# A change to a kernel

A Trainium2 kernel in Tile. Each change is traced through the code before it is run; then its result is given, and at the end why.

## The inputs

From the reference program:

~~~python
kernel_name = 'mk_sandwich_d1_jaxref_r8_e9f66d'
~~~

The reference program's inputs, by name, type and shape:

~~~text
L0_attn_x: float32 [1, 2048, 256]
L0_attn_wq_codes: float32 [256, 2048]
L0_attn_wq_scales: float32 [8, 2048]
L0_attn_bq: float32 [2048]
L0_attn_wk_codes: float32 [256, 2048]
L0_attn_wk_scales: float32 [8, 2048]
L0_attn_bk: float32 [2048]
L0_attn_wv_codes: float32 [256, 2048]
L0_attn_wv_scales: float32 [8, 2048]
L0_attn_bv: float32 [2048]
L0_attn_wo_codes: float32 [2048, 256]
L0_attn_wo_scales: float32 [64, 256]
L0_attn_bo: float32 [256]
L0_ffn_Wr: float32 [256, 8]
L0_ffn_Wg: float32 [8, 256, 176]
L0_ffn_Wu: float32 [8, 256, 176]
L0_ffn_Wd: float32 [8, 176, 256]
~~~

## The kernel

This version passes the check below. Parts that the changes do not touch are left out, as marked.

~~~python
from contextlib import ExitStack
import concourse.bass as bass
import concourse.tile as tile
from concourse import bass_isa, mybir
from concourse.masks import make_identity
from concourse._compat import with_exitstack
F32 = mybir.dt.float32
F32R = mybir.dt.float32r
BF = mybir.dt.bfloat16
HP = mybir.dt.float16
I32 = mybir.dt.int32
U32 = mybir.dt.uint32
AF = mybir.ActivationFunctionType
ALU = mybir.AluOpType
AX = mybir.AxisListType
PSUM = bass.MemoryType.PSUM
DRAM = bass.MemoryType.DRAM
S = 2048
D = 256
NH = 16
F = NH * 128
NT = S // 128
E = 8
I = 176
EI = E * I
NCH = EI // 128
EPS = 1e-5
ISQ = 1.0 / 128.0 ** 0.5
XS = 1024.0
PS = 16384.0
POOL_COLS = 512
@with_exitstack
def sandwich(
    ctx: ExitStack,
    tc: tile.TileContext,
    x: bass.AP,
# ... lines 37 to 46 left out
    wo_scales: bass.AP,
    bo: bass.AP,
    wr: bass.AP,
    wg: bass.AP,
    wu: bass.AP,
    wd: bass.AP,
    sel8: bass.AP,
    out: bass.AP,
):
    nc = tc.nc
    const = ctx.enter_context(tc.tile_pool(name="const", bufs=1))
    dram = ctx.enter_context(tc.tile_pool(name="dram", bufs=1, space=DRAM))
    ot_d = [dram.tile([128, 2, NH, 2, 256], HP, name=f"ot_d{b}") for b in range(4)]
    nhalf = const.tile([128, 4], F32)
    nc.gpsimd.memset(nhalf, -0.5)
    bT = const.tile([128, 3, NH], F32)
    bqs = const.tile([128, 2, NH], F32)
    sig = const.tile([128, 4, 3], F32)
    ssc = const.tile([128, 2], F32)
    sgv = const.tile([128, 1], F32)
    def rstd_of(mv, n, pool):
        v = pool.tile([128, n], F32, name="ln_v")
        nc.vector.tensor_scalar(v, mv[:, :, 1], EPS, None, ALU.add)
        r = pool.tile([128, n], F32, name="ln_r")
        nc.gpsimd.tensor_tensor(r, v, nhalf[:, :n], ALU.pow)
        return r
    manual = ctx.enter_context(tc.manual_schedule())
    ident = const.tile([128, 128], F32)
    iota8 = const.tile([128, 8], F32)
    one3 = const.tile([3, 128], F32)
    bvT = bT[:, 2]
    bv3 = const.tile([128, NH, 3], BF)
    rst = const.tile([128, 2, E], F32)
    rw = const.tile([128, 2, 2, E], F32R)
    res = const.tile([128, 2, NH], F32)
    def tail_consts(i):
        if i == 0:
            nc.sync.dma_start(out=rst, in_=wr.rearrange("(kc p) e -> p kc e", p=128))
            nc.gpsimd.iota(iota8, [[1, 8]], base=0, channel_multiplier=0,
                           allow_small_or_imprecise_dtypes=True)
        else:
            nc.gpsimd.tensor_copy(bv3[:, :, 0], bvT)
            nc.gpsimd.tensor_tensor(res[:, 0], bvT, bv3[:, :, 0], ALU.subtract)
            nc.gpsimd.tensor_copy(bv3[:, :, 1], res[:, 0])
            nc.gpsimd.tensor_tensor(res[:, 1], res[:, 0], bv3[:, :, 1], ALU.subtract)
            nc.gpsimd.tensor_copy(bv3[:, :, 2], res[:, 1])
            nc.gpsimd.tensor_copy(rw[:, 0], rst)
            nc.gpsimd.tensor_tensor(rw[:, 1], rst, rw[:, 0].bitcast(F32), ALU.subtract)
    small = ctx.enter_context(tc.tile_pool(name="small", bufs=4))
    proj_ctx = ExitStack()
    xpool = proj_ctx.enter_context(tc.tile_pool(name="xT", bufs=1, side="right"))
    xnT = xpool.tile([128, NT, 4, 128], HP)
    wpool = proj_ctx.enter_context(tc.tile_pool(name="w", bufs=2, side="right"))
    stage = proj_ctx.enter_context(tc.tile_pool(name="stage", bufs=1, side="right"))
    W = {}
    raw = {}
    def load_w(p, which, piece):
        codes, scales = {
            "q": (wq_codes, wq_scales),
            "k": (wk_codes, wk_scales),
            "v": (wv_codes, wv_scales),
        }[which]
        cols = bass.ts(p, 256)
        if piece == 0:
            raw[(p, which)] = (
                stage.tile([128, 2, 256], F32, name="st_s"),
                stage.tile([128, 2, 256], F32, name="st_c"),
            )
        sc, cd = raw[(p, which)]
# ... lines 116 to 121 left out
        else:
            kc = piece - 4
            nc.gpsimd.dma_start(out=cd[:, kc], in_=codes[bass.ts(kc, 128), cols])
    def weight_steps(h, t):
        if h % 2 == 1:
            v_at, p = 3, (h + 3) // 2
        else:
            v_at, p = None, h // 2 + 1
        if p >= NH // 2:
            return
        if h == 0:
            plan = {
                1: ("v", (0, 1, 2)), 2: ("v", (3, 4, 5)), 14: ("q", (0, 1, 2)),
                15: ("q", (3, 4, 5)),
            }
            plan.update({6 + i: ("k", (i,)) for i in range(6)})
            done = {5: "v", 13: "k"}
        elif v_at is None:
            plan = {i: ("k", (i,)) for i in range(6)}
            plan.update({8 + i: ("q", (i,)) for i in range(6)})
            done = {7: "k", 15: "q"}
        else:
            plan = {v_at + i: ("v", (i,)) for i in range(6)}
            done = {v_at + 7: "v"}
        if h == 1 and t == 1:
            dequant(1, "q")
        if t in plan:
            which, pieces = plan[t]
            for i in pieces:
                load_w(p, which, i)
        if t in done:
            dequant(p, done[t])
    IX = {"q": 0, "k": 1, "v": 2}
    def scale_s(which):
        f = sig[:, 2, IX[which] : IX[which] + 1]
        ps, sc, cd = raw[(0, which)]
        nc.scalar.activation(sc, ps, AF.Copy, scale=f)
        raw[(0, which)] = (sc, cd)
    def dequant(p, which):
        sc, cd = raw.pop((p, which))
        f = sig[:, 2, IX[which] : IX[which] + 1]
        if p > 0:
            nc.gpsimd.tensor_scalar(sc, sc, f, 1.0, ALU.mult, ALU.mult)
        w = wpool.tile([128, 2, 256], BF, name="w" + which)
        nc.gpsimd.tensor_tensor(w, cd, sc, ALU.mult)
        W[(p, which)] = w
    psA = ctx.enter_context(tc.tile_pool(name="psA", bufs=1, space=PSUM))
    psS = ctx.enter_context(tc.tile_pool(name="psS", bufs=3, space=PSUM))
    def s_pair():
        return psS.tile([128, 2, 512], F32, name="s", tag="s", bufs=3)
    kqv = ctx.enter_context(tc.tile_pool(name="kqv", bufs=2))
    soft_ctx, pt_ctx = ExitStack(), ExitStack()
    K = {}
    Q = {}
    V = {}
    pending = []
    def flush():
        while pending:
            pending.pop(0)()
    def proj_psum(tag):
        if tag == "s":
            return s_pair()[:, 0]
        return psA.tile([128, 512], F32, name="pj", tag=tag)
    def proj_qk(which, h, b, tag="pj", wide=None):
        w = W[(h // 2, which)]
        bias = bqs[:, IX[which], h : h + 1]
        ps = proj_psum(tag)
        col = bass.ts(h % 2, 128)
        n = 0
        for kc in range(2):
            for hl in range(2):
                nc.tensor.matmul(
                    ps, w[:, kc, col], xnT[:, 4 * b : 4 * b + 4, hl * 2 + kc, :],
                    start=(n == 0), stop=(n == 3),
                )
                n += 1
        t = kqv.tile([128, 2, 512], HP, name=which + "T", bufs=8 if which == "k" else 2)
        if wide is None:
            nc.scalar.activation(t[:, 0, :], ps, AF.Identity, bias=bias)
            pending.append(lambda: nc.vector.scalar_tensor_tensor(
                t[:, 1, :], ps, bias, t[:, 0, :], ALU.add, ALU.subtract
            ))
        else:
            t32 = wide.tile([128, 512], F32, name="t32")
            nc.scalar.activation(t32, ps, AF.Identity, bias=bias)
            nc.gpsimd.tensor_copy(t[:, 0, :], t32)
            nc.gpsimd.tensor_tensor(t[:, 1, :], t32, t[:, 0, :], ALU.subtract)
        (Q if which == "q" else K)[(h, b)] = t
    def proj_v(p, t0, n, tag="pj", wide=None):
        w = W[(p, "v")]
        ps = proj_psum(tag)
        for j in range(n):
            i = 0
            for kc in range(2):
                for hl in range(2):
                    nc.tensor.matmul(
                        ps[:, bass.ts(j, 256)], xnT[:, t0 + j, hl * 2 + kc, :],
                        w[:, kc, :], start=(i == 0), stop=(i == 3),
                    )
                    i += 1
        if t0 % 4 == 0:
            V[(p, t0 // 4)] = kqv.tile([128, 2, 4, 256], HP, name="v", bufs=8)
        v = V[(p, t0 // 4)]
        sl = slice(t0 % 4, t0 % 4 + n)
        psv = ps[:, : n * 256].rearrange("p (t d) -> p t d", d=256)
        if wide is None:
            nc.scalar.copy(v[:, 0, sl, :], psv)
            pending.append(lambda: nc.vector.tensor_tensor(
                v[:, 1, sl, :], psv, v[:, 0, sl, :], ALU.subtract
            ))
        else:
            t32 = wide.tile([128, 512], F32, name="t32")[:, : n * 256].rearrange(
                "p (t d) -> p t d", d=256
            )
            nc.scalar.copy(t32, psv)
            nc.gpsimd.tensor_copy(v[:, 0, sl, :], t32)
            nc.gpsimd.tensor_tensor(v[:, 1, sl, :], t32, v[:, 0, sl, :], ALU.subtract)
    with tc.tile_pool(name="start", bufs=4) as st:
        xv = x.rearrange("b (c p t) d -> p (b c) t d", p=128, t=4)
        xts = [st.tile([128, 4, D], F32, name="xt") for c in range(4)]
        s8 = st.tile([8, 2, 128], F32, bufs=1)
        smax = st.tile([128, 3, 128], F32, bufs=1)
        b48 = st.tile([48, 128], F32, bufs=1)
        sc8 = st.tile([8, 3, 256], F32, bufs=1)
# ... lines 246 to 257 left out
        for i, (which, codes, scales) in enumerate(
            (("k", wk_codes, wk_scales), ("q", wq_codes, wq_scales), ("v", wv_codes, wv_scales))
        ):
            nc.gpsimd.dma_start(out=sc8[:, i], in_=scales[:, 0:256])
            cd = st.tile([128, 2, 256], F32, name="cd0", bufs=3)
# ... lines 263 to 268 left out
        def scale_bcast(which, ps):
            i, cd = cds[which]
            for kc in range(2):
                nc.tensor.matmul(
                    ps[:, bass.ts(kc, 256)], s8[:, kc], sc8[:, i], start=True, stop=True
                )
            sc = st.tile([128, 2, 256], F32, name="sc0", bufs=3)
            raw[(0, which)] = (ps.rearrange("p (k n) -> p k n", k=2), sc, cd)
        sm = st.tile([128, 8], F32, bufs=1)
        t3 = st.tile([3, 6], F32, bufs=1)
        sgp = {}
        def sig_bias():
            ps = psA.tile([128, 512], F32, name="bps", tag="pj")
            nc.tensor.transpose(ps[:, :48], b48, ident[:48, :48])
            sgp["b"] = ps
        def sig_local():
            ps = sgp["b"][:, :48].rearrange("p (i h) -> p i h", i=3)
            nc.vector.tensor_reduce(
                sm[:, 3:5], ps[:, 0:2], AX.X, ALU.max, apply_absolute_value=True
            )
            nc.vector.scalar_tensor_tensor(
                sm[:, 0:2], sm[:, 3:5], 1.0 / XS, sm[:, 0:2], ALU.mult, ALU.max
            )
            nc.vector.tensor_copy(bT, ps)
        def sig_rows():
            ps = psA.tile([128, 512], F32, name="smt", tag="pj")
            nc.tensor.transpose(ps[:3, :128], sm[:, 0:3], ident)
            sgp["t"] = ps
        def sig_pow():
            nc.vector.tensor_reduce(t3[:, 0:1], sgp["t"][:3, :128], AX.X, ALU.max)
            nc.vector.tensor_scalar(t3[:, 1:2], t3[:, 0:1], 1e-30, None, ALU.max)
            nc.vector.tensor_scalar(
                t3.bitcast(I32)[:, 2:3], t3.bitcast(I32)[:, 1:2], 0x7F800000, None,
                ALU.bitwise_and,
            )
            nc.vector.tensor_scalar(t3[:, 3:6], ident[:3, :3], t3[:, 2:3], None, ALU.mult)
            ps = psA.tile([128, 512], F32, name="sgb", tag="pj")
            nc.tensor.matmul(ps[:, :3], one3, t3[:, 3:6], start=True, stop=True)
            sgp["s"] = ps
        def sig_all():
            nc.vector.tensor_scalar(sig[:, 0], sgp["s"][:, :3], 0.125, None, ALU.mult)
            nc.vector.reciprocal(sig[:, 1], sig[:, 0])
            nc.vector.tensor_scalar(sig[:, 2], sig[:, 1], 1.0 / XS, None, ALU.mult)
        def sig_rest():
            for i in range(2):
                nc.vector.tensor_scalar(
                    bqs[:, i], bT[:, i], sig[:, 1, i : i + 1], None, ALU.mult
                )
            nc.vector.scalar_tensor_tensor(
                ssc[:, 0:1], sig[:, 0, 0:1], ISQ, sig[:, 0, 1:2], ALU.mult, ALU.mult
            )
            nc.vector.tensor_scalar(ssc[:, 1:2], ssc[:, 0:1], -1.0, None, ALU.mult)
        mvs, rs, nbs, xns, xps = {}, {}, {}, {}, {}
        def ln0_stats(c, between=None):
            mvs[c] = st.tile([128, 4, 2], F32, name="mv")
            bs = st.tile([128, 4, 6], F32, name="bs")
# ... lines 325 to 330 left out
            v = st.tile([128, 4], F32, name="v0")
# ... lines 332 to 334 left out
            rs[c] = st.tile([128, 4], F32, name="r0")
            nc.gpsimd.tensor_tensor(rs[c], v, nhalf, ALU.pow)
        def ln0_nb(c):
            nbs[c] = st.tile([128, 4], F32, name="nb0")
            nc.vector.scalar_tensor_tensor(
                nbs[c], mvs[c][:, :, 0], -1.0, rs[c], ALU.mult, ALU.mult
            )
        def ln0_norm(c, eng):
            xns[c] = st.tile([128, 4, D], F32, name="xn", bufs=4)
# ... lines 344 to 355 left out
        def ln0_tr(c):
            xps[c] = s_pair()
            for t in range(4):
                for kc in range(2):
                    nc.tensor.transpose(
                        xps[c][:, kc, bass.ts(t, 128)], xns[c][:, t, bass.ts(kc, 128)], ident
                    )
        def xn_part(c, hl):
            return xnT[:, 4 * c : 4 * c + 4, 2 * hl : 2 * hl + 2, :].rearrange(
                "p t k q -> p k t q"
            )
        def ln0_high(c):
            nc.scalar.copy(
                xn_part(c, 0), xps[c].rearrange("p k (t q) -> p k t q", q=128)
            )
        def ln0_low(c):
            nc.vector.tensor_tensor(
                xn_part(c, 1), xps[c].rearrange("p k (t q) -> p k t q", q=128),
                xn_part(c, 0), ALU.subtract,
            )
# ... lines 376 to 390 left out
        scale_bcast("v", psA.tile([128, 512], F32, name="scv", tag="pv"))
# ... lines 392 to 422 left out
    pt = pt_ctx.enter_context(tc.tile_pool(name="pt", bufs=2, reuse_waits="tile"))
    soft = soft_ctx.enter_context(tc.tile_pool(name="soft", bufs=2, reuse_waits="tile"))
    PT, PTL = {}, {}
    def scores_half(h, t, half, m):
        q = Q[(h, t // 4)]
        qc = bass.ts(t % 4, 128)
# ... lines 429 to 437 left out
        return s
    def negmax(m):
        nc.vector.tensor_scalar(
            m[:, 2:3], m[:, 0:1], m[:, 1:2], ssc[:, 1:2], ALU.max, ALU.mult
        )
    def softmax(pair, m):
        p = soft.tile([128, S], F32, name="p")
        for i, s in enumerate(pair):
            nc.scalar.activation(
                p[:, bass.ts(i, 1024)], s,
                AF.Exp, bias=m[:, 2:3], scale=ssc[:, 0:1], accum_out=m[:, 3 + i : 4 + i],
            )
        return p
    def recip(m):
        nc.vector.tensor_scalar(
            m[:, 5:6], m[:, 3:4], m[:, 4:5], 1.0 / PS, ALU.add, ALU.mult
        )
        nc.vector.reciprocal(m[:, 6:7], m[:, 5:6])
    def high_part(h, t, m, p):
        ph = soft.tile([128, S], HP, name="ph", bufs=3)
        nc.scalar.activation(ph, p, AF.Copy, scale=m[:, 6:7])
        if t % 4 == 0:
            PT[(h, t // 4)] = pt.tile([128, 4, 16, 128], HP, name="pth")
        nc.sync.dma_start_transpose(
            out=PT[(h, t // 4)][:, t % 4], in_=ph
        )
        return ph
    LOW = {}
    def low_half(half, h, t, m, p, ph):
        if half == 0:
            LOW[(h, t)] = soft.tile([128, S], HP, name="pl")
# ... lines 469 to 473 left out
        if half == 1:
            if t % 4 == 0:
                PTL[(h, t // 4)] = pt.tile([128, 4, 16, 128], HP, name="ptl")
            nc.sync.dma_start_transpose(
                out=PTL[(h, t // 4)][:, t % 4], in_=LOW.pop((h, t))
            )
    pvps = {}
    def halves(t):
        return t.rearrange("p (f q) -> p f q", f=2)
    PV_ORDER = [(c, i) for c in range(16) for i in (0, 1)]
    PV_ORDER += [(c, 2) for c in range(16)]
    def pv_part(h, b, e):
        if e == 0:
            pvps[(h, b)] = psA.tile([128, 512], F32, name="pv")
        ps = pvps[(h, b)]
        dc = bass.ts(h % 2, 128)
        for n in range(6 * e, 6 * e + 6):
            c, i = PV_ORDER[n]
            d = (PTL if i == 2 else PT)[(h, b)]
            nc.tensor.matmul(
                ps, V[(h // 2, c // 4)][:, i % 2, c % 4, dc], d[:, :, c, :],
                start=(n == 0), stop=(n == 47),
            )
        if e == 7:
            if (h, b) == (NH - 1, 3):
                o = kqv.tile([128, 2, 2, 256], HP, name="o_last", tag="v", bufs=8)
                ps2 = halves(ps)
                nc.scalar.activation(o[:, :, 0, :], ps2, AF.Copy, scale=1.0 / PS)
                nc.vector.scalar_tensor_tensor(
                    o[:, :, 1, :], ps2, 1.0 / PS, o[:, :, 0, :], ALU.mult, ALU.subtract
                )
            else:
                o = soft.tile([128, 2, 2, 256], HP, name="o", bufs=1)
                t32 = soft.tile([128, 512], F32, name="t32")
                nc.scalar.activation(t32, ps, AF.Copy, scale=1.0 / PS)
                nc.gpsimd.tensor_copy(o[:, :, 0, :], halves(t32))
                nc.gpsimd.tensor_tensor(
                    o[:, :, 1, :], halves(t32), o[:, :, 0, :], ALU.subtract
                )
            nc.gpsimd.dma_start(
                out=ot_d[b][:, :, h].rearrange("p f l q -> p f (l q)"),
                in_=o.rearrange("p f l q -> p f (l q)"),
            )
    QK = {0: ("q", 0, 1), 2: ("k", 1, 0), 4: ("q", 0, 2), 6: ("k", 1, 1),
          8: ("q", 0, 3), 10: ("k", 1, 2), 12: ("q", 1, 0), 14: ("k", 1, 3)}
    def fill(h, t):
        p = h // 2
        if h == 0 and t < 6:
            proj_v(0, 4 + 2 * t, 2, "pv")
        if t in QK:
            kind, dh, b = QK[t]
            if h + dh < NH:
                proj_qk(kind, h + dh, b, wide=soft)
        elif h % 2 == 0:
            if t in (3, 5) and h > 0:
                proj_v(p, 12 + (t - 3) // 2, 1, wide=soft)
            elif t == 7 and h > 0:
                proj_v(p, 14, 2, wide=soft)
            elif t >= 9 and p + 1 < NH // 2:
                proj_v(p + 1, (t - 9) // 2, 1, wide=soft)
        elif p + 1 < NH // 2:
            proj_v(p + 1, 4 + t // 2, 1, wide=soft)
    def pv_unit(u):
        n, e = divmod(u - PVLAG, 8)
        if 0 <= n < 4 * NH:
            pv_part(n // 4, n % 4, e)
    wo = []
    so = wo_scales.rearrange("(h b) n -> b h n", b=4)
    co = wo_codes.rearrange("(h p) n -> p h n", p=128)
    wo_raw = {}
    def load_wo_part(j, part):
        hs = slice(2 * j, 2 * j + 2)
        if part == 0:
            wo_raw[j] = (
                stage.tile([128, 2, D], F32, name="wos", tag="st_s"),
                stage.tile([128, 2, D], F32, name="woc", tag="st_c"),
            )
        sc, cd = wo_raw[j]
        if part < 2:
            for b in (2 * part, 2 * part + 1):
                nc.gpsimd.dma_start(
                    out=sc[32 * b : 32 * b + 32],
                    in_=so[b : b + 1, hs].to_broadcast([32, 2, D]),
                )
        else:
            nc.gpsimd.dma_start(out=cd, in_=co[:, hs])
    def load_wo(j, pool, tags, bufs):
        hs = slice(2 * j, 2 * j + 2)
        sc = pool.tile([128, 2, D], F32, name="wos", tag=tags[0], bufs=bufs)
        for b in range(4):
            nc.scalar.dma_start(
                out=sc[32 * b : 32 * b + 32],
                in_=so[b : b + 1, hs].to_broadcast([32, 2, D]),
            )
        cd = pool.tile([128, 2, D], F32, name="woc", tag=tags[1], bufs=bufs)
        nc.sync.dma_start(out=cd, in_=co[:, hs])
        wo_raw[j] = (sc, cd)
    def dequant_wo(j):
        sc, cd = wo_raw.pop(j)
        if j % 4 == 0:
            wo.append(kqv.tile([128, 8, D], BF, name="wo", tag="v", bufs=8))
        hs = slice(2 * (j % 4), 2 * (j % 4) + 2)
        nc.gpsimd.tensor_tensor(wo[j // 4][:, hs], cd, sc, ALU.mult)
    def bias_row():
        pb = psA.tile([128, 512], F32, name="pb", tag="pj")
        for h in range(NH):
            nc.tensor.matmul(
                pb[:3, :D], bv3[:, h, :], wo[h // 8][:, h % 8, :],
                start=(h == 0), stop=(h == NH - 1),
            )
        b3 = small.tile([3, D], F32, name="b3", bufs=1)
        nc.scalar.copy(b3, pb[:3, :D])
        return b3
    def bias_row2(b3):
        pb2 = psA.tile([128, 512], F32, name="pb2", tag="pj")
        nc.tensor.matmul(pb2[:, :D], one3, b3, start=True, stop=True)
        nc.vector.tensor_tensor(crow, pb2[:, :D], crow, ALU.add)
    def split_piece(dst, stg, on_pool):
        nc.scalar.copy(dst[0], stg)
        eng = nc.gpsimd if on_pool else nc.vector
        eng.tensor_tensor(dst[1], stg, dst[0].bitcast(F32), ALU.subtract)
    gu_raw = {}
    def load_gu(src, i, pool, tag, bufs, eng=None):
        kc, eh = divmod(i, 2)
        stg = pool.tile([128, 4, I], F32, name="gu_raw", tag=tag, bufs=bufs)
        (eng or nc.sync).dma_start(
            out=stg,
            in_=src.rearrange("e (kc p) i -> kc p e i", p=128)[kc][:, 4 * eh : 4 * eh + 4],
        )
        return stg
    def split_gu(dst, i, stg, on_pool):
        kc, eh = divmod(i, 2)
        cs = slice(64 * eh, 64 * eh + 64)
        split_piece(
            (dst[:, 0, kc, :, cs], dst[:, 1, kc, :, cs]),
            stg.rearrange("p e i -> p (e i)").rearrange("p (r c) -> p c r", c=NCH), on_pool,
        )
    OIN = {}
    def load_oi(b, half, j, tag="kT"):
        oi = kqv.tile(
            [128, 4, 2, 256], HP, name="oi", tag=tag, bufs={"kT": 8, "v": 8}[tag]
        )
        nc.sync.dma_start(
            out=oi.rearrange("p h l q -> p (h l q)"),
            in_=ot_d[b][:, half, 4 * j : 4 * j + 4].rearrange("p h l q -> p (h l q)"),
        )
        OIN[(b, half, j)] = oi
    PVLAG = 13
    NS = NH * NT
    prev = None
    gw, crow = None, None
    gst = {}
    WO_LOAD = (0, 2, 4, 6, 8)
    WG_LOAD = (7, 9, 10, 11)
    def late(t):
        nonlocal gw, crow
        if t in WO_LOAD:
            load_wo(3 + WO_LOAD.index(t), kqv, ("kT", "kT"), 8)
        if t - 1 in WO_LOAD:
            dequant_wo(3 + WO_LOAD.index(t - 1))
        if t == 13:
            bias_row2(gst.pop("b3"))
        if t == 12:
            gst["b3"] = bias_row()
        if t == 9:
            proj_ctx.close()
            rp = ctx.enter_context(tc.tile_pool(name="gw", bufs=1, side="right"))
            gw = rp.tile([128, 2, 2, NCH, 128], F32R)
            crow = rp.tile([128, D], F32)
            nc.sync.dma_start(out=crow, in_=bo.partition_broadcast(128))
        if 10 <= t < 14:
            split_gu(gw, t - 10, gst.pop(t - 10), True)
        if t in WG_LOAD:
            i = WG_LOAD.index(t)
            gst[i] = load_gu(wg, i, kqv, "kT", 8)
        if t == 9:
            load_oi(0, 1, 0, "v")
        if 11 <= t < 15:
            load_oi(0, 0, t - 11)
    X1 = {}
    XV = x.rearrange("b (c p t) d -> p (b c) t d", p=128, t=4)
    defer = False
    prev2 = None
    for g in range(NS + 2):
        h, t = divmod(g, NT)
        live = g < NS
        if live:
            m = small.tile([128, 8], F32, name="m", bufs=6)
            s0 = scores_half(h, t, 0, m)
            if g == 0:
                proj_v(0, 0, 2)
                proj_v(0, 2, 2, "pv")
        if g == NS:
            load_oi(0, 1, 1)
            load_oi(0, 1, 2)
            load_oi(0, 1, 3)
        if prev is not None:
            recip(prev[2])
        if prev2 is not None:
            low_half(1, *prev2)
        flush()
        if defer:
            pv_unit(2 * g - 1)
            defer = False
        pv_unit(2 * g)
        if prev is not None:
            prev = (*prev, high_part(*prev))
        if live:
            s1 = scores_half(h, t, 1, m)
            negmax(m)
            p = softmax((s0, s1), m)
        if prev is not None:
            low_half(0, *prev)
        prev2 = prev
        first = live and (2 * g + 1 - PVLAG) % 8 == 0
        if not first:
            pv_unit(2 * g + 1)
        if live:
            fill(h, t)
        if first and h == NH - 1:
            defer = True
        elif first:
            pv_unit(2 * g + 1)
        if live:
            prev = (h, t, m, p)
        else:
            prev = None
        if live:
            weight_steps(h, t)
        if h == 0 and t in (8, 9):
            tail_consts(t - 8)
        if h == NH - 2 and t in (8, 12):
            dequant_wo(t // 4 - 2)
        if h == NH - 1 and t == 0:
            dequant_wo(2)
        if h == NH - 2 and t >= 4 and t % 4 < 3:
            load_wo_part(t // 4 - 1, t % 4)
        if h == NH - 1:
            late(t)
        if g == NS:
            X1[0] = kqv.tile([128, 4, D], F32, name="x1_0", tag="kT", bufs=8)
            nc.sync.dma_start(out=X1[0], in_=XV[:, 0])
    UEND = 2 * (NS + 2)
    AT, MV, XT, CT = {}, {}, {}, {}
    OPS = {}
    def aux_psum(shape, dtype, name, tag):
        if tag == "s":
            return psS.tile(shape, dtype, name=name + "_s", tag="s", bufs=3)
        return psA.tile(shape, dtype, name=name, tag=tag)
    def op_mm(b, half, js, tag="pj"):
        if js[0] == 0:
            if half == 0:
                AT[b] = uwp.tile([128, 4, D], F32, name="at", bufs=2)
                MV[b] = small.tile([128, 4, 2], F32, name="mv")
            OPS[(b, half)] = aux_psum([128, 2, D], F32, "op", tag)
        ps = OPS[(b, half)]
        for j in js:
            oi = OIN.pop((b, half, j))
            for t in range(2):
                for hh in range(4):
                    for hl in range(2):
                        nc.tensor.matmul(
                            ps[:, t], oi[:, hh, hl, bass.ts(t, 128)],
                            wo[j // 2][:, 4 * (j % 2) + hh, :],
                            start=(j == 0 and t == 0 and hh == 0 and hl == 0),
                            stop=(j == 3 and t == 1 and hh == 3 and hl == 1),
                        )
        if js[-1] == 3:
            at = AT[b]
            tt = slice(2 * half, 2 * half + 2)
            nc.vector.scalar_tensor_tensor(
                at[:, tt], ps, sig[:, 0, 2:3],
                crow.unsqueeze(1).to_broadcast([128, 2, D]), ALU.mult, ALU.add,
            )
            stats(at, MV[b], 2 * half, 2 * half + 2)
    def op_pass(b, half, tag="pj"):
        op_mm(b, half, (0, 1, 2, 3), tag)
    def stats(src, mv, t0, t1):
        bs = small.tile([128, 4, 6], F32, name="bs")
        for t in range(t0, t1):
            nc.vector.bn_stats(bs[:, t], src[:, t, :])
        for t in range(t0, t1):
            nc.vector.bn_aggr(mv[:, t, :], bs[:, t])
    def norm(dst, src, mv, r):
        for t in range(4):
            nc.vector.tensor_scalar(
                dst[:, t, :], src[:, t, :], mv[:, t, 0:1], r[:, t : t + 1],
                ALU.subtract, ALU.mult,
            )
    R1, R2, MV2 = {}, {}, {}
    def ln_a(b):
        R1[b] = rstd_of(MV[b], 4, small)
    def ln_b1(b):
        norm(AT[b], AT[b], MV[b], R1[b])
        nc.vector.tensor_tensor(X1[b], AT[b], X1[b], ALU.add)
    def ln_b2(b):
        MV2[b] = small.tile([128, 4, 2], F32, name="mv2")
        stats(X1[b], MV2[b], 0, 4)
        R2[b] = rstd_of(MV2[b], 4, small)
    def ln_c(b):
        norm(AT[b], X1[b], MV2[b], R2[b])
    def tr(b, kc, tag="pj"):
        xn = AT[b]
        if kc == 0 and b == 0:
            XT[b] = [
                kqv.tile([128, 2, 512], F32R, name="xT0", tag="v", bufs=8)
                for _ in range(2)
            ]
        elif kc == 0:
            xt = tl.tile([128, 2, 2, 512], F32R, name="xT", bufs=2)
            XT[b] = [xt[:, 0], xt[:, 1]]
        xh, xl = XT[b]
        ps = aux_psum([128, 512], F32, "trp", tag)
        for t in range(4):
            nc.tensor.transpose(ps[:, bass.ts(t, 128)], xn[:, t, bass.ts(kc, 128)], ident)
        nc.scalar.copy(xh[:, kc], ps)
        nc.vector.tensor_tensor(xl[:, kc], ps, xh[:, kc].bitcast(F32), ALU.subtract)
    LGT, LG, CW = {}, {}, {}
    def router_a(b, tag="pj"):
        xT = XT[b]
        ps = aux_psum([8, 512], F32, "rp", tag)
        n = 0
        for kc in range(2):
            for a, w in ((0, 0), (1, 0), (0, 1)):
                nc.tensor.matmul(
                    ps, rw[:, w, kc, :], xT[a][:, kc, :], start=(n == 0), stop=(n == 5)
                )
                n += 1
        if b == 0:
            LGT[b] = kqv.tile([8, 512], F32, name="lgT0", tag="v", bufs=8)
        else:
            LGT[b] = tl.tile([8, 512], F32, name="lgT", tag="sg", bufs=3)
        nc.scalar.copy(LGT[b], ps)
    def router_b(b, tag="pj"):
        ps = aux_psum([128, 4, 8], F32, "lgp", tag)
        for t in range(4):
            nc.tensor.transpose(ps[:, t], LGT[b][:, bass.ts(t, 128)], ident[:8, :8])
        lg = small.tile([128, 4, 8], F32, name="lg", bufs=1)
        nc.vector.tensor_copy(lg, ps)
        mx = small.tile([128, 4, 8], F32, name="mx", bufs=1)
        ix = small.tile([128, 4, 8], U32, name="ix", bufs=1)
        for t in range(4):
            nc.vector.max(mx[:, t, :], lg[:, t, :])
        for t in range(4):
            nc.vector.max_index(ix[:, t, :], mx[:, t, :], lg[:, t, :])
        d12 = small.tile([128, 4, 2], F32, name="d12", bufs=1)
        nc.vector.tensor_tensor(d12[:, :, 0], mx[:, :, 0], mx[:, :, 1], ALU.subtract)
        nc.vector.tensor_tensor(d12[:, :, 1], mx[:, :, 1], mx[:, :, 0], ALU.subtract)
        w12 = small.tile([128, 4, 2], F32, name="w12", bufs=1)
        nc.scalar.activation(w12, d12, AF.Sigmoid)
        ixf = small.tile([128, 4, 2], F32, name="ixf", bufs=1)
        nc.vector.tensor_copy(ixf, ix[:, :, 0:2])
        LG[b] = (ixf, w12)
    def router_c(b):
        ixf, w12 = LG.pop(b)
        cw = small.tile([128, 2, 4, 8], F32, name="cw", bufs=1)
        sh = [128, 2, 4, 8]
        io = iota8.unsqueeze(1).unsqueeze(1).to_broadcast(sh)
        nc.vector.tensor_tensor(
            cw, io, ixf.rearrange("p t j -> p j t").unsqueeze(3).to_broadcast(sh),
            ALU.is_equal,
        )
        nc.vector.tensor_tensor(
            cw, cw, w12.rearrange("p t j -> p j t").unsqueeze(3).to_broadcast(sh), ALU.mult
        )
        cx = tl.tile([128, 4, 8, 16], F32, name="cx", tag="sg", bufs=3)
        sx = [128, 4, 8, 16]
        nc.vector.tensor_tensor(
            cx, cw[:, 0].unsqueeze(3).to_broadcast(sx), cw[:, 1].unsqueeze(3).to_broadcast(sx),
            ALU.add,
        )
        CW[b] = cx
    CU = {}
    def router_d(b, tag="pj"):
        cx = CW.pop(b)
        pc = aux_psum([128, 512], F32, "pct", tag)
        for t in range(4):
            nc.tensor.transpose(
                pc[:, bass.ts(t, 128)], cx[:, t].rearrange("p e r -> p (e r)"), ident
            )
        CU[b] = tl.tile([128, 512], F32, name="cu", bufs=2)
        nc.scalar.copy(CU[b], pc)
    HS, DPS = {}, {}
    def gate_up(b, c):
        xT = XT[b]
        ps = psS.tile([128, 2, 512], F32, name="gup", tag="s", bufs=3)
# ... lines 860 to 868 left out
        sg = tl.tile([128, 512], F32, name="sg", bufs=3)
        cu = CU[b]
        cg = tl.tile([128, 512], F32, name="cg", bufs=2)
        hh = tl.tile([128, 2, 512], F32R, name="hh", bufs=3)
        ends = b == 3 and c >= NCH - 2
        parts = 2 if b == 3 and c == NCH - 1 else 1
        def low(f):
            fs = bass.ts(f, 512 // parts)
            nc.scalar.copy(hh[:, 0, fs], sg[:, fs])
            (nc.vector if ends else nc.gpsimd).tensor_tensor(
                hh[:, 1, fs], sg[:, fs], hh[:, 0, fs].bitcast(F32), ALU.subtract
            )
# ... lines 881 to 890 left out
    def down(b, c):
        hh = HS.pop((b, c))
        if c == 0:
            two = psS.tile([128, 4, D], F32, name="dps", tag="s", bufs=3)
            one = psA.tile([128, 2, D], F32, name="dpa", tag="pj") if b == 3 else two
# ... lines 896 to 905 left out
    YT = {}
    def fin0(b):
        y = kqv.tile([128, 4, D], F32, name="y", tag="v", bufs=8)
        nc.scalar.copy(y, DPS.pop(b)[1])
        YT[b] = y
    MV3, R3 = {}, {}
    def fin1(b):
        MV3[b] = small.tile([128, 4, 2], F32, name="mv3")
        stats(YT[b], MV3[b], 0, 4)
        R3[b] = rstd_of(MV3[b], 4, small)
    def fin2(b):
        y = YT[b]
        norm(y, y, MV3[b], R3[b])
        nc.vector.tensor_tensor(y, y, X1[b], ALU.add)
        nc.sync.dma_start(
            out=OV[:, b], in_=y
        )
    def loads(b, n=8):
        for i in range(n):
            load_oi(b, i // 4, i % 4)
    def fin_last(b):
        y = kqv.tile([128, 4, D], F32, name="y", tag="v", bufs=8)
        mv = small.tile([128, 4, 2], F32, name="mv3")
        r = []
        for half, dps in enumerate(DPS[b]):
            t0 = 2 * half
            stats(dps, mv, t0, t0 + 2)
            r.append(rstd_of(mv[:, t0 : t0 + 2], 2, small))
        nb = small.tile([128, 2], F32, name="nb", bufs=1)
        for t in range(2):
            nc.vector.tensor_scalar(
                y[:, t, :], DPS[b][0][:, t, :], mv[:, t, 0:1], r[0][:, t : t + 1],
                ALU.subtract, ALU.mult,
            )
        nc.vector.scalar_tensor_tensor(
            nb, mv[:, 2:4, 0], -1.0, r[1], ALU.mult, ALU.mult
        )
        for t in range(2):
# ... lines 944 to 946 left out
            )
        for half in range(2):
            ts_ = slice(2 * half, 2 * half + 2)
            nc.vector.tensor_tensor(y[:, ts_], y[:, ts_], X1[b][:, ts_], ALU.add)
            nc.sync.dma_start(out=OV[:, b, ts_], in_=y[:, ts_])
    OV = out.rearrange("b (c p t) d -> p (b c) t d", p=128, t=4)
    pv_unit(UEND)
    soft_ctx.close()
    nc.scalar.activation(sgv, ssc[:, 0:1], AF.Sigmoid)
    uwp = ctx.enter_context(tc.tile_pool(name="uw", bufs=1, side="right", reuse_waits="tile"))
    ust = [load_gu(wu, i, uwp, "raw", 2) for i in range(2)]
    uw = uwp.tile([128, 2, 2, NCH, 128], F32R)
    for j in range(4):
        load_oi(1, 0, j)
    op_pass(0, 0, "s")
    op_pass(0, 1, "s")
    ln_a(0)
    ln_b1(0)
    ln_b2(0)
    pv_unit(UEND + 1)
    pv_unit(UEND + 2)
    pv_unit(UEND + 3)
    pv_unit(UEND + 4)
    op_mm(1, 0, (0, 1), "s")
    pv_unit(UEND + 5)
    pv_unit(UEND + 6)
    pv_unit(UEND + 7)
    ln_c(0)
    for i in range(2):
        split_gu(uw, i, ust[i], True)
        ust.append(load_gu(wu, i + 2, uwp, "raw", 2))
    for j in range(4):
        load_oi(1, 1, j)
    tr(0, 0, "s")
    tr(0, 1, "s")
    pv_unit(UEND + 8)
    router_a(0, "s")
    op_mm(1, 0, (2,), "s")
    router_b(0, "s")
    for i in range(2, 4):
        split_gu(uw, i, ust[i], True)
    pt_ctx.close()
    tl = ctx.enter_context(tc.tile_pool(name="tl", bufs=1, reuse_waits="tile"))
    dw = tl.tile([128, 2, NCH, D], F32R)
    dsrc = wd.rearrange("e i d -> (e i) d").rearrange("(p c) d -> p c d", c=NCH)
    def load_d(c0):
        stg = uwp.tile([128, 4, D], F32, name="draw", tag="raw", bufs=2)
        c1 = min(c0 + 4, NCH)
        nc.sync.dma_start(out=stg[:, : c1 - c0], in_=dsrc[:, c0:c1])
        return stg, c0, c1
    def split_d(stg, c0, c1):
        split_piece((dw[:, 0, c0:c1], dw[:, 1, c0:c1]), stg[:, : c1 - c0], True)
    def load_x1(b):
        if b == 1:
            X1[b] = kqv.tile([128, 4, D], F32, name="x1_1", tag="v", bufs=8)
        else:
            X1[b] = tl.tile([128, 4, D], F32, name=f"x1_{b}")
        nc.sync.dma_start(out=X1[b], in_=XV[:, b])
    load_x1(1)
    d0 = load_d(0)
    router_c(0)
    op_mm(1, 0, (3,), "s")
    router_d(0, "s")
    d1 = load_d(4)
    split_d(*d0)
    split_d(*d1)
    op_mm(1, 1, (0, 1, 2, 3), "s")
    ln_a(1)
    d2 = load_d(8)
    PREP = {
# ... lines 1017 to 1024 left out
    PREP2 = {
        5: [lambda b: op_pass(b, 0)],
        7: [lambda b: op_pass(b, 1)],
        8: [ln_a],
        9: [ln_b1],
        10: [ln_b2],
    }
    FIRST = {
        0: [lambda: ln_b1(1)],
        1: [lambda: ln_b2(1)],
        2: [lambda: ln_c(1), lambda: split_d(*d2), lambda: load_x1(2)],
        3: [lambda: op_pass(2, 0, "pv")],
        5: [lambda: tr(1, 0), lambda: op_pass(2, 1, "pv"), lambda: loads(3, 7)],
        6: [lambda: tr(1, 1)],
        7: [lambda: router_a(1)],
# ... lines 1040 to 1043 left out
    FIN = {2: fin1, 3: fin2}
    loads(2)
    for q in range(4 * NCH + 2):
        b, c = divmod(q, NCH)
        if b < 4:
            gate_up(b, c)
        if q >= 2:
            pb, pc_ = divmod(q - 2, NCH)
            down(pb, pc_)
            if pc_ == NCH - 1 and pb < 3:
                fin0(pb)
        if b == 0:
            for f in FIRST.get(c, []):
                f()
        elif b < 3:
# ... lines 1059 to 1069 left out
_INS = [
# ... lines 1071 to 1076 left out
def kernel(**inputs):
# ... lines 1078 to 1082 left out
    def add(name, a):
        a = np.ascontiguousarray(a)
        arrays[name] = a
        args.append(
            nc.dram_tensor(name, a.shape, mybir.dt.from_np(a.dtype), kind="ExternalInput").ap()
        )
# ... lines 1089 to 1095 left out
    args.append(nc.dram_tensor("out_0", (1, S, D), F32, kind="ExternalOutput").ap())
# ... lines 1097 to 1101 left out
~~~

## The check

Each version is built for the chip and then run in the instruction-level simulator with its race detector on. The run must end, and the outputs must be finite and agree with the reference within bounds. A version can fail by a data race, a semaphore race, a deadlock, NaN or inf, wrong values, a read of memory that it has not written, or a refusal by the build. The simulator fills memory that was never written with NaN and refuses most reads of bytes that still belong to an earlier tile. Tile gives a tile its slot at its first write; tiles of one tag take their slots in the order in which the code first writes them, while other ready work may be reordered; a deadlock over slots is found when the kernel is built.

## Change 1, to the kernel above

~~~diff
--- before.py
+++ after.py
@@ -57,6 +57,7 @@
     const = ctx.enter_context(tc.tile_pool(name="const", bufs=1))
     dram = ctx.enter_context(tc.tile_pool(name="dram", bufs=1, space=DRAM))
     ot_d = [dram.tile([128, 2, NH, 2, 256], HP, name=f"ot_d{b}") for b in range(4)]
+    wo_d = dram.tile([128, NH, D], BF, name="wo_d")
     nhalf = const.tile([128, 4], F32)
     nc.gpsimd.memset(nhalf, -0.5)
     bT = const.tile([128, 3, NH], F32)
@@ -182,7 +183,7 @@
         if tag == "s":
             return s_pair()[:, 0]
         return psA.tile([128, 512], F32, name="pj", tag=tag)
-    def proj_qk(which, h, b, tag="pj", wide=None):
+    def proj_qk(which, h, b, tag="pj", wide=None, slot=None):
         w = W[(h // 2, which)]
         bias = bqs[:, IX[which], h : h + 1]
         ps = proj_psum(tag)
@@ -195,7 +196,10 @@
                     start=(n == 0), stop=(n == 3),
                 )
                 n += 1
-        t = kqv.tile([128, 2, 512], HP, name=which + "T", bufs=8 if which == "k" else 2)
+        if slot is None:
+            t = kqv.tile([128, 2, 512], HP, name=which + "T", bufs=8 if which == "k" else 2)
+        else:
+            t = kqv.tile([128, 2, 512], HP, name="qT_l", tag=slot, bufs=8)
         if wide is None:
             nc.scalar.activation(t[:, 0, :], ps, AF.Identity, bias=bias)
             pending.append(lambda: nc.vector.scalar_tensor_tensor(
@@ -520,7 +524,10 @@
         p = h // 2
         if h == 0 and t < 6:
             proj_v(0, 4 + 2 * t, 2, "pv")
-        if t in QK:
+        if h == NH - 1:
+            if t < 3:
+                proj_qk("q", h, t + 1, wide=soft, slot="kT" if t > 0 else None)
+        elif t in QK:
             kind, dh, b = QK[t]
             if h + dh < NH:
                 proj_qk(kind, h + dh, b, wide=soft)
@@ -549,31 +556,39 @@
                 stage.tile([128, 2, D], F32, name="woc", tag="st_c"),
             )
         sc, cd = wo_raw[j]
-        if part < 2:
-            for b in (2 * part, 2 * part + 1):
-                nc.gpsimd.dma_start(
-                    out=sc[32 * b : 32 * b + 32],
-                    in_=so[b : b + 1, hs].to_broadcast([32, 2, D]),
-                )
+        if part < 4:
+            nc.gpsimd.dma_start(
+                out=sc[32 * part : 32 * part + 32],
+                in_=so[part : part + 1, hs].to_broadcast([32, 2, D]),
+            )
         else:
             nc.gpsimd.dma_start(out=cd, in_=co[:, hs])
-    def load_wo(j, pool, tags, bufs):
-        hs = slice(2 * j, 2 * j + 2)
-        sc = pool.tile([128, 2, D], F32, name="wos", tag=tags[0], bufs=bufs)
-        for b in range(4):
-            nc.scalar.dma_start(
-                out=sc[32 * b : 32 * b + 32],
-                in_=so[b : b + 1, hs].to_broadcast([32, 2, D]),
-            )
-        cd = pool.tile([128, 2, D], F32, name="woc", tag=tags[1], bufs=bufs)
-        nc.sync.dma_start(out=cd, in_=co[:, hs])
-        wo_raw[j] = (sc, cd)
     def dequant_wo(j):
         sc, cd = wo_raw.pop(j)
-        if j % 4 == 0:
+        w = stage.tile([128, 2, D], BF, name="wob")
+        nc.gpsimd.tensor_tensor(w, cd, sc, ALU.mult)
+        nc.gpsimd.dma_start(out=wo_d[:, 2 * j : 2 * j + 2], in_=w)
+    def wo_steps(h, t):
+        if h % 2 == 0 or h >= NH - 1:
+            return
+        if h < NH - 3:
+            plan = {11: (0, 1), 12: (2, 3), 13: (4,)}
+            j, done = h // 2, 15
+        elif t < 8:
+            plan = {i: (i,) for i in range(5)}
+            j, done = 6, 7
+        else:
+            plan = {8 + i: (i,) for i in range(5)}
+            j, done = 7, 15
+        for part in plan.get(t, ()):
+            load_wo_part(j, part)
+        if t == done:
+            dequant_wo(j)
+    def load_wo(q):
+        if q % 2 == 0:
             wo.append(kqv.tile([128, 8, D], BF, name="wo", tag="v", bufs=8))
-        hs = slice(2 * (j % 4), 2 * (j % 4) + 2)
-        nc.gpsimd.tensor_tensor(wo[j // 4][:, hs], cd, sc, ALU.mult)
+        hs = slice(4 * (q % 2), 4 * (q % 2) + 4)
+        nc.gpsimd.dma_start(out=wo[q // 2][:, hs], in_=wo_d[:, 4 * q : 4 * q + 4])
     def bias_row():
         pb = psA.tile([128, 512], F32, name="pb", tag="pj")
         for h in range(NH):
@@ -609,11 +624,11 @@
             stg.rearrange("p e i -> p (e i)").rearrange("p (r c) -> p c r", c=NCH), on_pool,
         )
     OIN = {}
-    def load_oi(b, half, j, tag="kT"):
+    def load_oi(b, half, j, tag="kT", eng=None):
         oi = kqv.tile(
             [128, 4, 2, 256], HP, name="oi", tag=tag, bufs={"kT": 8, "v": 8}[tag]
         )
-        nc.sync.dma_start(
+        (eng or nc.sync).dma_start(
             out=oi.rearrange("p h l q -> p (h l q)"),
             in_=ot_d[b][:, half, 4 * j : 4 * j + 4].rearrange("p h l q -> p (h l q)"),
         )
@@ -623,33 +638,89 @@
     prev = None
     gw, crow = None, None
     gst = {}
-    WO_LOAD = (0, 2, 4, 6, 8)
-    WG_LOAD = (7, 9, 10, 11)
+    AT, MV, XT, CT = {}, {}, {}, {}
+    OPS = {}
+    def aux_psum(shape, dtype, name, tag):
+        if tag == "s":
+            return psS.tile(shape, dtype, name=name + "_s", tag="s", bufs=3)
+        return psA.tile(shape, dtype, name=name, tag=tag)
+    def op_mm(b, half, js, tag="pj"):
+        if js[0] == 0:
+            if half == 0:
+                if b == 0:
+                    AT[b] = kqv.tile([128, 4, D], F32, name="at0", tag="kT", bufs=8)
+                else:
+                    AT[b] = uwp.tile([128, 4, D], F32, name="at", bufs=2)
+                MV[b] = small.tile([128, 4, 2], F32, name="mv")
+            OPS[(b, half)] = aux_psum([128, 2, D], F32, "op", tag)
+        ps = OPS[(b, half)]
+        for j in js:
+            oi = OIN.pop((b, half, j))
+            for t in range(2):
+                for hh in range(4):
+                    for hl in range(2):
+                        nc.tensor.matmul(
+                            ps[:, t], oi[:, hh, hl, bass.ts(t, 128)],
+                            wo[j // 2][:, 4 * (j % 2) + hh, :],
+                            start=(j == 0 and t == 0 and hh == 0 and hl == 0),
+                            stop=(j == 3 and t == 1 and hh == 3 and hl == 1),
+                        )
+        if js[-1] == 3:
+            at = AT[b]
+            tt = slice(2 * half, 2 * half + 2)
+            nc.vector.scalar_tensor_tensor(
+                at[:, tt], ps, sig[:, 0, 2:3],
+                crow.unsqueeze(1).to_broadcast([128, 2, D]), ALU.mult, ALU.add,
+            )
+            stats(at, MV[b], 2 * half, 2 * half + 2)
+    def op_pass(b, half, tag="pj"):
+        op_mm(b, half, (0, 1, 2, 3), tag)
+    def stats(src, mv, t0, t1):
+        bs = small.tile([128, 4, 6], F32, name="bs")
+        for t in range(t0, t1):
+            nc.vector.bn_stats(bs[:, t], src[:, t, :])
+        for t in range(t0, t1):
+            nc.vector.bn_aggr(mv[:, t, :], bs[:, t])
+    def norm(dst, src, mv, r):
+        for t in range(4):
+            nc.vector.tensor_scalar(
+                dst[:, t, :], src[:, t, :], mv[:, t, 0:1], r[:, t : t + 1],
+                ALU.subtract, ALU.mult,
+            )
+    GW_LOAD = {1: (0, "kT"), 4: (1, "v"), 5: (2, "v"), 6: (3, "kT")}
+    GW_SPLIT = {4: 0, 6: 1, 8: 2, 10: 3}
+    OI_LOAD = {
+        0: (0, 2, "kT"), 7: (1, 0, "kT"), 9: (1, 1, "v"), 11: (1, 2, "v"),
+        12: (0, 3, "kT"), 13: (1, 3, "kT"),
+    }
+    OI_USE = {3: (0, (0,)), 4: (0, (1,)), 5: (0, (2,)), 13: (0, (3,)), 14: (1, (0, 1)),
+              15: (1, (2, 3))}
+    def early(t):
+        if 7 <= t < 11:
+            load_wo(t - 7)
+        if t in (12, 14):
+            load_oi(0, 0, t // 2 - 6, "v", nc.gpsimd)
+        if t == 14:
+            gst["b3"] = bias_row()
     def late(t):
         nonlocal gw, crow
-        if t in WO_LOAD:
-            load_wo(3 + WO_LOAD.index(t), kqv, ("kT", "kT"), 8)
-        if t - 1 in WO_LOAD:
-            dequant_wo(3 + WO_LOAD.index(t - 1))
-        if t == 13:
-            bias_row2(gst.pop("b3"))
-        if t == 12:
-            gst["b3"] = bias_row()
-        if t == 9:
+        if t == 3:
             proj_ctx.close()
             rp = ctx.enter_context(tc.tile_pool(name="gw", bufs=1, side="right"))
             gw = rp.tile([128, 2, 2, NCH, 128], F32R)
             crow = rp.tile([128, D], F32)
-            nc.sync.dma_start(out=crow, in_=bo.partition_broadcast(128))
-        if 10 <= t < 14:
-            split_gu(gw, t - 10, gst.pop(t - 10), True)
-        if t in WG_LOAD:
-            i = WG_LOAD.index(t)
-            gst[i] = load_gu(wg, i, kqv, "kT", 8)
-        if t == 9:
-            load_oi(0, 1, 0, "v")
-        if 11 <= t < 15:
-            load_oi(0, 0, t - 11)
+            nc.gpsimd.dma_start(out=crow, in_=bo.partition_broadcast(128))
+        if t in OI_USE:
+            op_mm(0, *OI_USE[t])
+        if t == 6:
+            bias_row2(gst.pop("b3"))
+        if t in GW_SPLIT:
+            split_gu(gw, GW_SPLIT[t], gst.pop(GW_SPLIT[t]), True)
+        if t in GW_LOAD:
+            i, tag = GW_LOAD[t]
+            gst[i] = load_gu(wg, i, kqv, tag, 8, nc.gpsimd)
+        if t in OI_LOAD:
+            load_oi(0, *OI_LOAD[t], nc.gpsimd)
     X1 = {}
     XV = x.rearrange("b (c p t) d -> p (b c) t d", p=128, t=4)
     defer = False
@@ -663,10 +734,6 @@
             if g == 0:
                 proj_v(0, 0, 2)
                 proj_v(0, 2, 2, "pv")
-        if g == NS:
-            load_oi(0, 1, 1)
-            load_oi(0, 1, 2)
-            load_oi(0, 1, 3)
         if prev is not None:
             recip(prev[2])
         if prev2 is not None:
@@ -702,64 +769,17 @@
             weight_steps(h, t)
         if h == 0 and t in (8, 9):
             tail_consts(t - 8)
-        if h == NH - 2 and t in (8, 12):
-            dequant_wo(t // 4 - 2)
-        if h == NH - 1 and t == 0:
-            dequant_wo(2)
-        if h == NH - 2 and t >= 4 and t % 4 < 3:
-            load_wo_part(t // 4 - 1, t % 4)
+        if live:
+            wo_steps(h, t)
+        if h == NH - 2:
+            early(t)
         if h == NH - 1:
             late(t)
         if g == NS:
             X1[0] = kqv.tile([128, 4, D], F32, name="x1_0", tag="kT", bufs=8)
-            nc.sync.dma_start(out=X1[0], in_=XV[:, 0])
+            nc.gpsimd.dma_start(out=X1[0], in_=XV[:, 0])
+            load_oi(1, 0, 0, "kT", nc.gpsimd)
     UEND = 2 * (NS + 2)
-    AT, MV, XT, CT = {}, {}, {}, {}
-    OPS = {}
-    def aux_psum(shape, dtype, name, tag):
-        if tag == "s":
-            return psS.tile(shape, dtype, name=name + "_s", tag="s", bufs=3)
-        return psA.tile(shape, dtype, name=name, tag=tag)
-    def op_mm(b, half, js, tag="pj"):
-        if js[0] == 0:
-            if half == 0:
-                AT[b] = uwp.tile([128, 4, D], F32, name="at", bufs=2)
-                MV[b] = small.tile([128, 4, 2], F32, name="mv")
-            OPS[(b, half)] = aux_psum([128, 2, D], F32, "op", tag)
-        ps = OPS[(b, half)]
-        for j in js:
-            oi = OIN.pop((b, half, j))
-            for t in range(2):
-                for hh in range(4):
-                    for hl in range(2):
-                        nc.tensor.matmul(
-                            ps[:, t], oi[:, hh, hl, bass.ts(t, 128)],
-                            wo[j // 2][:, 4 * (j % 2) + hh, :],
-                            start=(j == 0 and t == 0 and hh == 0 and hl == 0),
-                            stop=(j == 3 and t == 1 and hh == 3 and hl == 1),
-                        )
-        if js[-1] == 3:
-            at = AT[b]
-            tt = slice(2 * half, 2 * half + 2)
-            nc.vector.scalar_tensor_tensor(
-                at[:, tt], ps, sig[:, 0, 2:3],
-                crow.unsqueeze(1).to_broadcast([128, 2, D]), ALU.mult, ALU.add,
-            )
-            stats(at, MV[b], 2 * half, 2 * half + 2)
-    def op_pass(b, half, tag="pj"):
-        op_mm(b, half, (0, 1, 2, 3), tag)
-    def stats(src, mv, t0, t1):
-        bs = small.tile([128, 4, 6], F32, name="bs")
-        for t in range(t0, t1):
-            nc.vector.bn_stats(bs[:, t], src[:, t, :])
-        for t in range(t0, t1):
-            nc.vector.bn_aggr(mv[:, t, :], bs[:, t])
-    def norm(dst, src, mv, r):
-        for t in range(4):
-            nc.vector.tensor_scalar(
-                dst[:, t, :], src[:, t, :], mv[:, t, 0:1], r[:, t : t + 1],
-                ALU.subtract, ALU.mult,
-            )
     R1, R2, MV2 = {}, {}, {}
     def ln_a(b):
         R1[b] = rstd_of(MV[b], 4, small)
@@ -956,21 +976,17 @@
     uwp = ctx.enter_context(tc.tile_pool(name="uw", bufs=1, side="right", reuse_waits="tile"))
     ust = [load_gu(wu, i, uwp, "raw", 2) for i in range(2)]
     uw = uwp.tile([128, 2, 2, NCH, 128], F32R)
-    for j in range(4):
+    for j in range(1, 4):
         load_oi(1, 0, j)
-    op_pass(0, 0, "s")
-    op_pass(0, 1, "s")
     ln_a(0)
     ln_b1(0)
     ln_b2(0)
-    pv_unit(UEND + 1)
-    pv_unit(UEND + 2)
-    pv_unit(UEND + 3)
-    pv_unit(UEND + 4)
     op_mm(1, 0, (0, 1), "s")
-    pv_unit(UEND + 5)
-    pv_unit(UEND + 6)
-    pv_unit(UEND + 7)
+    for e in range(1, 5):
+        pv_unit(UEND + e)
+    op_mm(1, 0, (2, 3), "s")
+    for e in range(5, 8):
+        pv_unit(UEND + e)
     ln_c(0)
     for i in range(2):
         split_gu(uw, i, ust[i], True)
@@ -981,7 +997,6 @@
     tr(0, 1, "s")
     pv_unit(UEND + 8)
     router_a(0, "s")
-    op_mm(1, 0, (2,), "s")
     router_b(0, "s")
     for i in range(2, 4):
         split_gu(uw, i, ust[i], True)
@@ -1005,7 +1020,6 @@
     load_x1(1)
     d0 = load_d(0)
     router_c(0)
-    op_mm(1, 0, (3,), "s")
     router_d(0, "s")
     d1 = load_d(4)
     split_d(*d0)
~~~

### Trace

1. The hunks, in order.
- `wo_d`: DRAM, [128,16,256] BF.
- `proj_qk` gains `slot`: a q tile may use tag "kT" (8 slots).
- `fill`: for h=15, q projections run at t=0,1,2.
- `load_wo_part` has five parts. `dequant_wo` goes through `wob` (stage) to `wo_d`. `wo_steps` schedules both, and `load_wo` reads `wo_d` into `wo` (tag "v").
- `load_oi` takes an engine.
- `op_mm` and its helpers move above the main loop. AT[0] becomes tag "kT", and OPS defaults to PSUM tag "pj".
- `early` and `late` carry new tables: GW_LOAD, GW_SPLIT, OI_LOAD, OI_USE, and `bias_row2` at t=6.
- The loop calls `wo_steps` and `early`. X1[0] and oi(1,0,0) load at g==NS.
- The tail drops both `op_pass(0, ...)` calls and groups `op_mm(1,0)` as (0,1) and (2,3).

2. Space. `wob` adds 2*256*2 = 1024 bytes. Printed tiles while attention runs, each padded to 32 bytes: const 1952; small 3008; kqv 8*4096 + 8*4096 + 2*2048 = 69632; pt 65536; soft 16384+12288+8192+2048+4096 = 43008; right side 16384+6144+5120 = 27648. The sum is 210784 bytes. The Trainium skill's SBUF page gives about 208 KiB usable, so about 2,000 bytes remain over the printed tiles. `gw` plus `crow` is 22528+1024 = 23552, less than the 27648 that `proj_ctx.close()` frees. It fits.

3. Stage slots (one each of st_s, st_c, wob). At h=1, `dequant(1, "q")` runs at t=1, v loads at t=3..8, v dequant at t=10, wo parts at t=11..13, and `dequant_wo(0)` at t=15. At h=11 the same pattern gives j=5. At h=12, k loads at 0..5 with dequant at 7, and q at 8..13 with dequant at 15. At h=13, `weight_steps` returns because p=8, so j=6 uses t=0..7 and j=7 uses t=8..15. j covers 0..7 and every earlier reader is issued before the next write.

4. Does every read of `wo_d` have a writer? `load_wo(q)` reads heads 4q..4q+3 at h=14, t=7..10. The writers are j=0..7, the last at h=13, t=15, each covering 2j..2j+1, all 16 heads. Both sides are Tile tiles, so the DRAM dependency is tracked. `nc.gpsimd.tensor_tensor` works on SBUF only, and the DMA does not cast (BF to BF). Closed.

5. Are "v" slots available for `wo`? V(6,*) is last read by head 13, b=3, e=7: u = 13+55*8+7 = 460, issued at g=230, which is h=14, t=6. `load_wo(0)` comes at t=7. Then wo0, wo1, oi(0,0,0) and oi(0,0,1) take the four freed slots. At h=15, t=4, gw piece 1 follows the last use of oi(0,0,0) at t=3. At t=5, piece 2 follows oi(0,0,1), used at t=4. Splits at t=6 and t=8 free them before the oi loads at t=9 and t=11. With slots taken from the free pool, this closes.

6. Tag "kT" at h=15. K(15,0..3) hold four. The other four go to oi(0,0,2) at t=0, Q(15,2) and gw0 at t=1, and Q(15,3) at t=2. gw0 is split at t=4 and oi(0,0,2) used at t=5, making room for gw3 (t=6) and oi(1,0) (t=7). gw3 leaves at t=10 and Q(15,2) after t=11. At t=13, `at0`, oi(0,0,3), oi(0,1,0), Q(15,3) and four K tiles make eight. oi(0,0,3) is finished by the matmuls before oi(0,1,3) loads. AT[0] is named at t=3 but gets its slot at its write at t=13.

7. Does closing `proj_ctx` at t=3 cut a reader? The last xnT and W readers are the q projections at h=15, t=0,1,2. `fill` precedes `late`. v of pair 7 ends at h=14, t=7, and K(15,3) at h=14, t=14. Nothing reads them later.

8. PSUM tag "pj": `psA` has `bufs=1`, so one bank. Who uses it at h=15?
- t=0,1,2: `proj_qk` tiles, released by the `nc.scalar.activation(t32, ps, ...)` copy.
- t=3: `op_mm(0, 0, (0,))` makes `OPS[(0, 0)]` with default `tag="pj"` and writes it with start=True.
- t=4 and t=5: j=1 and j=2 write the same tile.
- t=6: OI_USE has no entry, but `late` runs `bias_row2(gst.pop("b3"))`, whose first write is into `psA.tile(..., name="pb2", tag="pj")`.
- t=13: j=3 writes OPS[(0,0)]. Only then does `if js[-1] == 3:` evacuate it with `scalar_tensor_tensor(at[:, tt], ps, ...)`.

9. Could `pb2` get its bank at t=6? The only "pj" slot belongs to the op tile, whose accessors include the t=13 matmuls and the evacuation. Its release waits for them. On TensorE the `pb2` matmul comes earlier in code than the j=3 matmuls, and the kernel's `tc.manual_schedule()` keeps each engine's instructions in the order written. So the `pb2` matmul waits for a release that depends on matmuls behind it.

10. Could reordering j=3 ahead of `pb2` rescue it? The evacuation reads `crow`, and `bias_row2` writes it: `nc.vector.tensor_tensor(crow, pb2[:, :D], crow, ALU.add)`. That write precedes the evacuation in code, so the evacuation depends on it. The cycle is: `pb2` needs release of op; release needs the evacuation; the evacuation needs the new `crow`; the new `crow` needs `pb2`. No schedule that keeps these dependencies escapes it.

11. Does another tag apply? `OI_USE` passes only half and js, and `bias_row2` names "pj" explicitly. Tag "pv" is used by `pv_part` alone. In the previous version `bias_row2` ran at t=13 and `op_pass(0, 0, "s")` came after the loop, so no op tile was open over it.

12. Remaining places. `bias_row` at h=14, t=14 holds "pj" only until its `nc.scalar.copy`, and `wo` is complete by t=10. The t=14 and t=15 half-1 tile opens after half 0 is evacuated. In the tail, `op_mm(1,0,(0,1),"s")` and (2,3) have oi(1,0,0..3) loaded before them, and the intervening `pv_unit` calls use "pv". No further cycle appears there.

13. Weighing: space, stage slots, "v" and "kT" slots and `wo_d` all close. The single "pj" bank is held by the half-finished output projection from t=3 to t=13 while `pb2` asks for it at t=6, with a true data cycle through `crow`. This is certain on every schedule and should appear as a slot deadlock when the kernel is built.

Verdict before the run: it deadlocks (chance of passing: 3 in 100).

### Result

The version deadlocked.

~~~text
DeadlockException: Deadlock detected!
Tile pb2_13918 (needed by I-13919, InstMatmult from kernel.py::604) is waiting for a slot of tag 'pj' of pool 'psA' (bufs=1); all of that tag's slots are held by op_13735.
If the tiles on a line above must be live at the same time, raise bufs= for their tag or give some of them another tag.
  line 1111, in kernel: with tile.TileContext(nc) as tc:
~~~

## Trying a fix

Steps 8 to 10 found it: pb2_13918, needed by I-13919, waits for the one slot of tag 'pj' of 'psA' that op_13735 holds. The `pb2` tile needs another bank; "pv" lies between two accumulations at t=6, whereas bufs=2 would need a ninth bank.

~~~diff
--- before.py
+++ after.py
@@ -601,5 +601,5 @@
         return b3
     def bias_row2(b3):
-        pb2 = psA.tile([128, 512], F32, name="pb2", tag="pj")
+        pb2 = psA.tile([128, 512], F32, name="pb2", tag="pv")
         nc.tensor.matmul(pb2[:, :D], one3, b3, start=True, stop=True)
         nc.vector.tensor_tensor(crow, pb2[:, :D], crow, ALU.add)
~~~

At h=15, t=6, g is 246: `pv_unit(2 * g)` is unit 479 after the lag, e=7, and unit 480, e=0, is deferred to the next step. `pb2` therefore falls between two "pv" tiles and needs only the earlier evacuation; its own reader needs `crow`, loaded at t=3. PSUM stays at eight banks. The remaining risk is a fault in the new slot tables or `wo_d` traffic that the deadlock hid; the recounted kT and v slots close. Chance of passing: 85 in 100.

The patched version passed the check.

The run confirms that the build finds slots for all tiles and that the results agree; the patched version was not run on a chip. The patch cures the fault and keeps the new schedule. It gives up some freedom: unit 480 now also waits for the `crow` addition, hence for the `bo` load. Calling `bias_row2` at t=3, below the load of `crow` and above `op_mm`, is another place to mend.

## Why change 1 failed

The rule that decides is in the code: a tag with bufs=1 cannot serve a second tile while an accumulation on it awaits its readout, and where that readout needs the second tile's result, neither can go on. The edges come from the single "pj" slot of `psA` and from `crow`. Before the change, `bias_row2` ran at t=13 and the first op tile opened only after the loop, under tag "s", so the two never overlapped.

On a chip. The build stops while the instructions are being ordered, so no program exists and nothing reaches a chip.

The trace in hindsight. Steps 8 to 10 decided the case, and they rest on no left-out line.

One step is false. Step 11 says 'Tag "pv" is used by `pv_part` alone'. The code also gives "pv" to `scale_bcast("v", ...)`, to two `proj_qk` calls before the loop, to `proj_v` at g=0 and at h=0, t<6, and to `op_pass(2, 0, "pv")` and `op_pass(2, 1, "pv")`; none of these falls in h=15, so the finding stands, and the patched version can borrow that bank at t=6.

Recounted and right: 210784 bytes with about 2,000 left, 23552 against 27648, u=460 at g=230, and eight "kT" slots at t=13. The passing run agrees with step 13 that the other slots close.

To carry over. When an accumulation is split over several loop trips, list every PSUM tile of the same tag first written between its first matmul and its readout. With bufs=1, check above all one whose result that readout needs.
